# A change to a kernel

A Trainium2 kernel in raw Bass. Each change is traced through the code before it is run; then its result is given, and at the end why.

## The inputs

The reference program's inputs, by name, type and shape:

~~~text
x: float32 [16, 256, 512]
ctx_2048: float32 [16, 256, 512]
L0_xattn_ssm_kernel: float32 [32, 512]
L0_xattn_D: float32 [32]
L0_ffn_router_w: float32 [512, 8]
L0_ffn_Wa: float32 [8, 512, 128]
L0_ffn_Wb: float32 [8, 128, 512]
~~~

## The kernel

This version passes the check below. Parts that the changes do not touch are left out, as marked.

~~~python
from contextlib import ExitStack
import concourse.bass as bass
from concourse import mybir
F32 = mybir.dt.float32
F32R = mybir.dt.float32r
ALU = mybir.AluOpType
ACT = mybir.ActivationFunctionType
AX_X = mybir.AxisListType.X
P = 128
B = 16
HD = 8
H = 32
L = 512
NB = L // P
HALF = 2
BH = B // HALF
CH = HD * BH
REC = 36 * BH
D4 = 3 * CH
D0 = D4 + CH // 2
QREC = REC + 3 * BH
CREC = CH + 3 * BH
NREC = NB * HALF
G = 4
NG = H // G
HEADS = 2
E = 8
RANK = 128
# ... lines 29 to 31 left out
PARTS = [(0, 0), (0, 1), (1, 0)]
TH = HEADS * P
USES = E + HEADS
# ... lines 35 to 37 left out
def head(g, s):
    return g * G + s
def loads(g, s, ring):
    return g * (G // ring) + s // ring + 1
def before(g, s, n):
    return isinstance(g, int) and head(g, s) < n
def exists(g, s):
    return not isinstance(g, int) or 0 <= head(g, s) < H
def half_no(g, j):
    return HEADS * g + j
def half_exists(g, j):
    return not isinstance(g, int) or 0 <= half_no(g, j) < H // HEADS
def half_before(g, j, n):
    return isinstance(g, int) and half_no(g, j) < n
def tile(j, i):
    return (HEADS * j + i) % G
def expert_steps(g, s, r):
    j, p = s // HEADS, s % HEADS * NB + r
# ... lines 56 to 80 stand in the diff
        toep = [sb(f"toep{k}", [P, 2, L], F32R) for k in range(2)]
        csum4 = sb("csum4", [P, NREC, CH // 2])
        csum2 = sb("csum2", [P, NREC, CH // 4])
# ... lines 84 to 92 stand in the diff
        w = sb("w", [P, NREC, REC])
        att = sb("att", [P, NREC, CH])
        kp = w[0:H].rearrange("p n c -> p (n c)")[:, 0:PAD]
# ... lines 96 to 110 stand in the diff
        red = sb("red", [P, 6, HEADS])
        ex = sb("ex", [P, HEADS, E])
# ... lines 113 to 137 stand in the diff
        s_x2, s_mo2, s_dev2, s_ve2 = sem("x2_ready"), sem("mean_steps2"), sem("deviations2"), sem("var_eps2")
        s_rs2, s_nn0, s_nn, s_rl = sem("rstd2_ready"), sem("length_part"), sem("squared_length"), sem("rlength_ready")
        s_res, s_xn, s_xT, s_xev = sem("residual_kept"), sem("xn_ready"), sem("xn_transposed"), sem("xn_high")
# ... lines 141 to 149 stand in the diff
            group(1)
            with eng.Fori(2, NG - 1) as g:
                group(g)
            group(NG - 1)
            group(NG)
        @block.sync
# ... lines 156 to 166 stand in the diff
                if not before(g, s, 2):
                    sp.wait_ge(s_y, NB * (head(g, s) - 1))
                for k in range(2):
                    sp.dma_start(toep[k][:, s % 2, :].bitcast(F32), bass.AP(padded[k].tensor, head(g, s) * PAD + 1, [[1, P], [1, L]]))\
                        .then_inc(s_t[s % 2], 16)
            load_x(0, 0)
            sp.dma_start(cst[:], consts).then_inc(s_const, 16)
            load_c(0, 0)
            sp.dma_start(kp[:, P:PAD], taps).then_inc(s_taps, 16)
            sp.dma_start(skips[:], skip).then_inc(s_taps, 16)
            load_x(0, 1)
            load_c(0, 1)
# ... lines 179 to 198 stand in the diff
                    if exists(g, s + 1):
                        load_toeplitz(g, s + 1)
                    if exists(g, s + 2):
# ... lines 202 to 211 stand in the diff
                k = tile(j, i)
                sp.wait_ge(s_eu, USES * half_no(g, j) + E + i + 1)
                sp.dma_start(out_t[head(g, HEADS * j + i)], res[:, k, :]).then_inc(s_out[k], 16)
            run(sp, group)
            store(NG, -1, 1)
            for i in range(G):
                sp.wait_ge(s_out[i], 16 * NG)
        @block.gpsimd
# ... lines 220 to 231 stand in the diff
                pool.wait_ge(s_cs, 3 * h + 2)
# ... lines 233 to 240 stand in the diff
                for d in (1, 2, 3):
                    nc.gpsimd.tensor_tensor(q[:, :, (d - 1) * CH:d * CH], q[:, :, D0:D0 + CH],
                                            q[:, :, D0 + d * BH:D0 + d * BH + CH], ALU.add).then_inc(s_qs, 1)
                nc.gpsimd.tensor_tensor(q[:, :, D4:D0], q[:, :, D0:D0 + 32], q[:, :, D0 + 32:D0 + 64], ALU.add)\
                    .then_inc(s_qs, 1)
            def lengths(g, s):
# ... lines 247 to 260 stand in the diff
            def group(g):
                for s in range(G):
                    if exists(g, s + 1):
                        prep(g, s + 1)
                    if exists(g, s - 1):
# ... lines 266 to 271 stand in the diff
            def q_out(g, s):
                h = head(g, s)
                act.wait_ge(s_qT, h + 1)
                if not before(g, s, 2):
                    act.wait_ge(s_wt, NB * (h - 1))
                src = t_ps[:].rearrange("p (n c) -> p n c", n=NREC)
                nc.scalar.copy(qs[:, s % 2, :, D0:D0 + CH], src).then_inc(s_qev, 1)
                nc.scalar.copy(qs[:, s % 2, :, REC:QREC], src[:, :, 0:3 * BH]).then_inc(s_qev, 1)
            def moments(row, h, k, total, nmean, dev, steps, done):
                nc.scalar.activation(junk[:], row, ACT.Copy, accum_out=total[:, k:k + 1]).then_inc(steps, 1)
                act.wait_ge(steps, 2 * h + 1)
                nc.scalar.mul(nmean[:, k:k + 1], total[:, k:k + 1], -1.0 / L).then_inc(steps, 1)
                act.wait_ge(steps, 2 * h + 2)
                nc.scalar.activation(junk[:], row, ACT.Square, bias=nmean[:, k:k + 1], accum_out=dev[:, k:k + 1])\
                    .then_inc(done, 1)
            def moments1(g, s):
                h, k = head(g, s), s % 2
                act.wait_ge(s_x[s % G], 16 * loads(g, s, G))
                if not before(g, s, 2):
                    act.wait_ge(s_qn, h - 1)
                if not before(g, s, 3):
                    act.wait_ge(s_dev2, h - 2)
                elif h:
                    act.wait_ge(s_dev1, h)
                moments(x_in[:, s % G, :], h, k, total1, nmean1, dev1, s_mo1, s_dev1)
            def moments2(g, s):
# ... lines 298 to 320 stand in the diff
                    act.wait_ge(s_e, USES * (half_no(g, j) - 2) + E)
                nc.scalar.copy(xn_t[0][:, j % 2, :, i * P:(i + 1) * P], m_ps[:].rearrange("p (c t) -> p c t", c=NB))\
                    .then_inc(s_xev, 1)
            def exponentials(g, j):
                act.wait_ge(s_rt, ROUTE * half_no(g, j) + 3)
                nc.scalar.activation(ex[:], lg[:, 1], ACT.Exp).then_inc(s_ex, 1)
# ... lines 327 to 333 stand in the diff
            def copy_weights(g, j, e):
                u = half_no(g, j)
                act.wait_ge(s_e, USES * u + e + 1)
# ... lines 337 to 342 stand in the diff
            def back(step, g, s, *n):
                if half_exists(g, s // HEADS - 2):
                    step(g, s // HEADS - 2, *n)
            def even_head(g, s):
                if exists(g, s + 1):
                    moments1(g, s + 1)
# ... lines 349 to 371 stand in the diff
                front(exponentials, g, s)
                if exists(g, s + 1):
                    split_pairs(g, s + 1)
                    q_out(g, s + 1)
                front(combine_high, g, s)
# ... lines 377 to 390 stand in the diff
        @block.tensor
        def _(pe):
            def transpose_blocks(out, block_of, done):
                for n in range(NB):
                    turned = pe.matmul(out[:, n * P:(n + 1) * P], block_of(n), ident, start=(n == 0),
                                       stop=(n == NB - 1), is_transpose=True, skip_group_check=True)
                turned.then_inc(done, 1)
            def turn_q(g, s):
                h = head(g, s)
                pe.wait_ge(s_qn, h + 1)
                if not before(g, s, 2):
                    pe.wait_ge(s_x2, h - 1)
                transpose_blocks(t_ps, lambda n: qn[:, n * P:(n + 1) * P], s_qT)
            def convolve(g, s, r):
                h = head(g, s)
                if r == 0:
                    pe.wait_ge(s_t[s % 2], 32 * loads(g, s, 2))
                    pe.wait_ge(s_pair, h + 1)
                if not (before(g, s, 1) and r < 2):
                    pe.wait_ge(s_wt, NB * h + r - 1)
                for f in range(HALF):
                    for n in range(r + 1):
                        for a, b in PARTS:
                            product = pe.matmul(y_ps[r % 2][f][:, 0:REC], toep[a][:, s % 2, (r - n) * P:(r - n + 1) * P],
                                                pair[b][:, s % 2, n * HALF + f, :], start=(n == 0 and (a, b) == PARTS[0]),
                                                stop=(n == r and (a, b) == PARTS[-1]))
                product.then_inc(s_y, 1)
            def turn_attention(g, s):
                h = head(g, s)
                pe.wait_ge(s_sum, SUMS * (h + 1))
                pe.wait_ge(s_qev, 2 * min(h + 2, H) if isinstance(g, int) else 2 * (h + 2))
                transpose_blocks(t_ps, lambda n: att[:, n * HALF:(n + 1) * HALF, :], s_att)
            def turn_x(g, j, i):
                n = half_no(g, j) * HEADS + i
                pe.wait_ge(s_xn, n + 1)
                if i > 0:
# ... lines 427 to 437 stand in the diff
                            product = pe.matmul(m_ps[:, i * E:(i + 1) * E], xn_t[a][:, j % 2, n, i * P:(i + 1) * P],
                                                wr[b][:, n, :], start=(i == 0 and n == 0 and (a, b) == PARTS[0]),
                                                stop=(i == HEADS - 1 and n == NB - 1 and (a, b) == PARTS[-1]),
                                                skip_group_check=True)
                product.then_inc(s_lg, 1)
            def turn_combine(u):
                pe.wait_ge(s_rt, ROUTE * (u + 1))
                for i in range(HEADS):
                    turned = pe.matmul(m_ps[0:E, i * P:(i + 1) * P], comb[:, i, :], ident, start=(i == 0),
                                       stop=(i == HEADS - 1), is_transpose=True, skip_group_check=True)
                turned.then_inc(s_cT, 1)
            def expert_bank(g, j, use):
                if use >= 2 or not half_before(g, j, 1):
                    pe.wait_ge(s_eu, USES * half_no(g, j) + use - 1)
            def hidden(g, j, e):
# ... lines 453 to 462 stand in the diff
                                            stop=(c == NB - 1 and (a, b) == PARTS[-1]), skip_group_check=True)
                product.then_inc(s_e, 1)
# ... lines 465 to 477 stand in the diff
                for what, j, n in expert_steps(g, s, r):
                    if what == "T":
                        turn_x(g, j, n)
                    if what == "L":
                        logits(g, j)
                    if what == "R":
                        turn_combine(half_no(g, j))
                    if what == "S":
                        hidden(g, j, n)
                    if what == "O":
                        outputs(g, j, *n)
            def group(g):
                for s in range(G):
                    for r in range(NB):
                        if exists(g, s):
                            convolve(g, s, r)
                        if r == 1 and exists(g, s - 1):
                            turn_attention(g, s - 1)
                        if r == 2 and exists(g, s + 1):
                            turn_q(g, s + 1)
                        experts(g, s, r)
            pe.wait_ge(s_const, 16)
            turn_q(0, 0)
            run(pe, group)
        @block.vector
        def _(dve):
# ... lines 504 to 542 stand in the diff
                if r == 0:
                    dve.wait_ge(s_qs, NB * (h + 1))
                    if not before(g, s, 1):
                        dve.wait_ge(s_sum, SUMS * h)
                for f in range(HALF):
                    n = r * HALF + f
                    weighted = nc.vector.tensor_tensor(w[:, n, :], y_ps[r % 2][f][:, 0:REC], qs[:, s % 2, n, 0:REC], ALU.mult)
                weighted.then_inc(s_wt, 1)
            def sum_pairs(g, s, part):
                h = head(g, s)
                a = w[:, :, D0:REC]
                a2 = a.rearrange("p n (t c) -> p n t c", t=2)
                first = SUMS * h
                def add(out, in0, in1, after):
                    if after:
                        dve.wait_ge(s_sum, first + after)
                    nc.vector.tensor_tensor(out, in0, in1, ALU.add).then_inc(s_sum, 1)
# ... lines 560 to 583 stand in the diff
                dve.wait_ge(s_rs2, h + 1)
                nc.vector.scalar_tensor_tensor(nn[:, i:i + 1], rstd2[:, i:i + 1], rstd2[:, i:i + 1], dev2[:, i:i + 1],
# ... lines 586 to 598 stand in the diff
                nc.vector.tensor_tensor(xn_t[1][:, j % 2, :, cols], m_ps[:].rearrange("p (c t) -> p c t", c=NB),
                                        xn_t[0][:, j % 2, :, cols].bitcast(F32), ALU.subtract).then_inc(s_xlo, 1)
            def scale_logits(g, j):
                u, k = half_no(g, j), tile(j, 0)
                dve.wait_ge(s_lg, u + 1)
                dve.wait_ge(s_rl, HEADS * (u + 1))
                nc.vector.tensor_tensor(lg[:, 0], m_ps[:, 0:HEADS * E].rearrange("p (i e) -> p i e", i=HEADS),
                                        rlen[:, k:k + HEADS].unsqueeze(2).to_broadcast([P, HEADS, E]), ALU.mult)\
                    .then_inc(s_rt, 1)
            def route(g, j):
# ... lines 609 to 611 left out
                done = [1]
                wide = lambda a: a.unsqueeze(2).to_broadcast([P, HEADS, E])
                lower = preference.unsqueeze(1).to_broadcast([P, HEADS, E])
                def step(ins):
                    done[0] += 1
                    ins.then_inc(s_rt, 1)
                    dve.wait_ge(s_rt, first + done[0])
# ... lines 619 to 630 left out
                step(nc.vector.tensor_tensor(lg[:, 0], lg[:, 3], lg[:, 4], ALU.add))
                dve.wait_ge(s_ex, u + 1)
                step(nc.vector.tensor_tensor(lg[:, 5], ex[:], lg[:, 0], ALU.mult))
                step(nc.vector.reduce_sum(red[:, 4], lg[:, 5], AX_X))
                step(nc.vector.reciprocal(red[:, 5], red[:, 4]))
                step(nc.vector.tensor_tensor(comb[:], lg[:, 5], wide(red[:, 5]), ALU.mult))
            def combine_low(g, j):
                u = half_no(g, j)
                dve.wait_ge(s_cH, u + 1)
                nc.vector.tensor_tensor(comb_t[32:32 + E, :], m_ps[0:E, 0:TH], comb_t[0:E, :].bitcast(F32), ALU.subtract)\
# ... lines 641 to 647 stand in the diff
                dve.wait_ge(s_e, USES * half_no(g, j) + E + i + 1)
                dve.wait_ge(s_res, head(g, HEADS * j + i) + 1)
                nc.vector.tensor_tensor(res[:, k, :], e_ps[i][:], res[:, k, :], ALU.add).then_inc(s_eu, 1)
            nc.vector.memset(kp[:, 0:P], 0.0)
            dve.wait_ge(s_taps, 32)
            nc.vector.tensor_tensor(kp[:, P:P + 1], kp[:, P:P + 1], skips[:], ALU.add).then_inc(s_padd, 1)
            dve.wait_ge(s_padd, 1)
            nc.vector.tensor_copy(kpp[0], kp).then_inc(s_padd, 1)
# ... lines 656 to 665 stand in the diff
            def back(step, g, s, *n):
                if half_exists(g, s // HEADS - 2):
                    step(g, s // HEADS - 2, *n)
            def even_head(g, s):
                this, following, preceding = exists(g, s), exists(g, s + 1), exists(g, s - 1)
                if following:
                    var_eps(head(g, s + 1), (s + 1) % 2, dev1, ve1, s_dev1, s_ve1)
                if preceding:
                    sum_pairs(g, s - 1, 2)
                if this:
                    weigh(g, s, 0)
# ... lines 677 to 704 stand in the diff
                back(weigh_hidden, g, s, 6)
                if this:
                    sum_pairs(g, s, 1)
                back(weigh_hidden, g, s, 7)
                front(xn_low, g, s, 1)
            def odd_head(g, s):
                this, following, preceding = exists(g, s), exists(g, s + 1), exists(g, s - 1)
                if following:
# ... lines 713 to 729 stand in the diff
                if this:
                    weigh(g, s, 2)
                back(finish, g, s, 0)
                if following:
                    split_pairs(g, s + 1)
                front(combine_low, g, s)
# ... lines 736 to 738 left out
                    sum_pairs(g, s, 1)
                back(finish, g, s, 1)
# ... lines 741 to 755 stand in the diff
    import concourse.bacc as bacc
    from concourse.bass_utils import run_bass_kernel_spmd
    x_t = np.asarray(x).reshape(HALF, BH, H, HD, L).transpose(2, 0, 3, 1, 4).reshape(H, P, L)
    c = np.asarray(ctx_2048).reshape(HALF, BH, H, HD, NB, P)[..., ::-1].transpose(2, 5, 4, 0, 3, 1)
# ... lines 760 to 766 stand in the diff
           "w_r": np.asarray(L0_ffn_router_w), "w_a": np.asarray(L0_ffn_Wa), "w_b": np.asarray(L0_ffn_Wb),
           "consts": consts, "select": select}
    nc = bacc.Bacc("TRN2", target_bir_lowering=False, num_devices=1)
    arrays, args = {}, []
    for name, a in ins.items():
        a = np.ascontiguousarray(a)
        arrays[f"in_{name}_dram"] = a
        args.append(nc.dram_tensor(f"in_{name}_dram", a.shape, mybir.dt.from_np(a.dtype), kind="ExternalInput").ap())
    args.append(nc.dram_tensor("out_dram", [H, P, L], F32, kind="ExternalOutput").ap())
# ... lines 776 to 779 left out
~~~

## The check

Each version is built for the chip and then run in the instruction-level simulator with its race detector on. The run must end, and the outputs must be finite and agree with the reference within bounds. A version can fail by a data race, a semaphore race, a deadlock, NaN or inf, wrong values, a read of memory that it has not written, or a refusal by the build. The simulator fills memory that was never written with NaN and refuses most reads of bytes that still belong to an earlier tile.

## Change 1, to the kernel above

~~~diff
--- before.py
+++ after.py
@@ -56,25 +56,29 @@
     back = [(what, j - 2, n) for what, n in BACK[p]] if half_exists(g, j - 2) else []
     front = [(what, j - 1, n) for what, n in FRONT[p]] if half_exists(g, j - 1) else []
     return back + front
-SUMS = 10
+SUMS = 9
 ROUTE = 17
 def build(nc, x_t, c_t, taps, skip, w_r, w_a, w_b, consts, select, out_t):
     padded = [nc.dram_tensor(f"padded_taps_{part}", [H, PAD], F32, kind="Internal").ap() for part in ("high", "low")]
     with ExitStack() as ctx:
         def sb(name, shape, dt=F32):
             return ctx.enter_context(nc.sbuf_tensor(name, shape, dt))
+        def parts(name, shape):
+            high = sb(name + "_high", shape, F32R)
+            place = nc.sbuf_base
+            low = sb(name + "_low", shape, F32R)
+            return (high, low), nc.alloc_sbuf_tensor_at(name, shape, F32, offset=place)
         def sem(name):
             return ctx.enter_context(nc.semaphore(name))
         def bank(name):
             return ctx.enter_context(nc.psum_tensor(name, [P, 512], F32))
         cst = sb("cst", [P, P + E])
         ident, preference = cst[:, 0:P], cst[:, P:P + E]
-        sel = sb("sel", [40, E, P], F32R)
+        ones_f, ones = sb("ones_f", [40, E]), sb("ones", [40, E], F32R)
         minus_half = sb("minus_half", [P, G])
-        wa = [sb(f"wa{k}", [P, NB, E, RANK], F32R) for k in range(2)]
-        wb = sb("wb", [P, E, L])
-        wr_f = sb("wr_f", [P, NB, E])
-        wr = [sb(f"wr{k}", [P, NB, E], F32R) for k in range(2)]
+        wa, wa_f = parts("wa", [P, NB, E, RANK])
+        wb, wb_f = parts("wb", [P, E, L])
+        wr, wr_f = parts("wr", [P, NB, E])
         skips = sb("skips", [H, 1])
         x_in = sb("x_in", [P, G, L])
         c_in = sb("c_in", [P, 2, NREC, CREC])
@@ -84,9 +88,7 @@
         half = sb("half", [P, NREC, BH])
         csum1 = sb("csum1", [P, NREC, BH])
         csum = sb("csum", [P, NREC, BH])
-        cdiff = sb("cdiff", [P, NREC, CH])
-        prod = sb("prod", [P, NREC, REC])
-        pair = [sb(f"pair{k}", [P, 2, NREC, REC], F32R) for k in range(2)]
+        pair, prod = parts("pair", [P, 2, NREC, REC])
         kpp = [pair[k][0:H, 1].rearrange("p n c -> p (n c)")[:, 0:PAD] for k in range(2)]
         qn = sb("qn", [P, L])
         qs = sb("qs", [P, 2, NREC, QREC])
@@ -96,15 +98,14 @@
         junk = sb("junk", [P, L])
         total1, nmean1, dev1 = sb("total1", [P, 2]), sb("nmean1", [P, 2]), sb("dev1", [P, 2])
         ve1 = sb("ve1", [P, 2])
-        rstd1 = sb("rstd1", [P, 2])
-        x2 = sb("x2", [P, G, L])
+        rstd1, shift1 = sb("rstd1", [P, 2]), sb("shift1", [P, 2])
         total2, nmean2, dev2 = sb("total2", [P, G]), sb("nmean2", [P, G]), sb("dev2", [P, G])
         ve2 = sb("ve2", [P, G])
-        rstd2 = sb("rstd2", [P, G])
+        rstd2, shift2 = sb("rstd2", [P, G]), sb("shift2", [P, G])
         nn = sb("nn", [P, G])
         nn2 = sb("nn2", [P, G])
         rlen = sb("rlen", [P, G])
-        xn = sb("xn", [P, 2, L])
+        xn = sb("xn", [P, L])
         xn_t = [sb(f"xn_t{k}", [P, 2, NB, TH], F32R) for k in range(2)]
         res = sb("res", [P, G, L])
         lg = sb("lg", [P, 6, HEADS, E])
@@ -113,25 +114,24 @@
         comb = sb("comb", [P, HEADS, E])
         comb_t = sb("comb_t", [40, TH], F32R)
         cw = sb("cw", [P, 2, TH])
-        hs = sb("hs", [P, E, TH])
-        wa_f = hs[:].rearrange("p e t -> p (e t)")
-        sel_f = res[0:40].rearrange("p i l -> p (i l)")[:, 0:E * P]
+        hs, hw = parts("hidden", [P, E, TH])
         y_ps = [[bank(f"y{i}{f}") for f in range(HALF)] for i in range(2)]
         t_ps = bank("t_ps")
         m_ps = bank("m_ps")
         e_ps = [bank("e0"), bank("e1")]
-        s_const, s_w, s_taps = sem("const_loaded"), sem("weights_loaded"), sem("taps_loaded")
+        s_const, s_taps = sem("const_loaded"), sem("taps_loaded")
         s_pad0, s_padd, s_padw = sem("pad_zeroed"), sem("padded_steps"), sem("padded_written")
-        s_stage, s_wah, s_wal = sem("weights_staged"), sem("weights_high"), sem("weights_low")
-        s_wrh, s_wrl = sem("router_high"), sem("router_low")
-        s_wb = sem("output_weights_loaded")
+        s_stage, s_high, s_low = sem("weights_staged"), sem("weights_high"), sem("weights_low")
+        s_ones, s_sel = sem("ones_loaded"), sem("ones_rounded")
         s_x = [sem(f"x_loaded{i}") for i in range(G)]
         s_c = [sem(f"c_loaded{i}") for i in range(2)]
         s_t = [sem(f"toep_loaded{i}") for i in range(2)]
-        s_sel, s_selr, s_half = sem("comb_rows_zeroed"), sem("select_rounded"), sem("minus_half_ready")
+        s_zero, s_half = sem("comb_rows_zeroed"), sem("halves_ready")
         s_mo1, s_dev1, s_ve1, s_rstd1 = sem("mean_steps1"), sem("deviations1"), sem("var_eps1"), sem("rstd1_ready")
         s_cs, s_csum, s_cd, s_pair = sem("channel_sum_steps"), sem("channel_sum"), sem("channel_diff"), sem("pairs_ready")
         s_prod, s_ph = sem("products"), sem("pairs_high")
+        s_sh1, s_sh2 = sem("shift1_ready"), sem("shift2_ready")
+        s_d23 = sem("part_sums")
         s_qn, s_qT, s_qev, s_qs = sem("q_normed"), sem("q_transposed"), sem("q_evacuated"), sem("q_sums")
         s_y, s_wt = sem("conv_done"), sem("weighted")
         s_sum, s_att = sem("sum_steps"), sem("att_transposed")
@@ -141,9 +141,12 @@
         s_xlo = sem("xn_low")
         s_lg, s_rt, s_ex = sem("logits"), sem("routing_steps"), sem("exp_done")
         s_cT, s_cH, s_cL = sem("combine_transposed"), sem("combine_high"), sem("combine_low")
-        s_cc = sem("combine_copied")
+        s_cc, s_hh, s_hl = sem("combine_copied"), sem("hidden_high"), sem("hidden_low")
         s_e, s_eu = sem("expert_done"), sem("expert_used")
         s_out = [sem(f"stored{i}") for i in range(G)]
+        weights = [[k[:] for k in (*wr, wr_f)]] + [[k[:, c] for k in (*wa, wa_f)] for c in range(NB)]
+        weights += [[k[:, n:n + E // 2] for k in (*wb, wb_f)] for n in (0, E // 2)]
+        WEIGHTS = [(0, 1), (2, 3), (4,), (5, 6)]
         block = ctx.enter_context(nc.Block())
         def run(eng, group):
             group(0)
@@ -156,11 +159,12 @@
         def _(sp):
             def load_x(g, s):
                 if not before(g, s, G):
-                    sp.wait_ge(s_x2, head(g, s - G) + 1)
+                    sp.wait_ge(s_res, head(g, s) - G + 1)
+                    sp.wait_ge(s_xn, head(g, s) - G + 1)
                 sp.dma_start(x_in[:, s % G, :], x_t[head(g, s)]).then_inc(s_x[s % G], 16)
             def load_c(g, s):
                 if not before(g, s, 2):
-                    sp.wait_ge(s_prod, 2 * (head(g, s) - 1))
+                    sp.wait_ge(s_prod, head(g, s) - 1)
                 sp.dma_start(c_in[:, s % 2], c_t[head(g, s)].rearrange("p (n c) -> p n c", n=NREC))\
                     .then_inc(s_c[s % 2], 16)
             def load_toeplitz(g, s):
@@ -179,20 +183,15 @@
             sp.wait_ge(s_padd, 3)
             for k in range(2):
                 sp.dma_start(padded[k], kpp[k].bitcast(F32)).then_inc(s_padw, 16)
-            load_x(0, 2)
-            sp.dma_start(sel_f, select).then_inc(s_w, 16)
-            sp.dma_start(wr_f[:], w_r.rearrange("(c p) e -> p c e", p=P)).then_inc(s_w, 16)
+            sp.dma_start(ones_f[:], select).then_inc(s_ones, 16)
+            sp.dma_start(wr_f[:], w_r.rearrange("(c p) e -> p c e", p=P)).then_inc(s_stage, 16)
             sp.wait_ge(s_padw, 32)
             load_toeplitz(0, 0)
-            def stage(k):
-                if k:
-                    sp.wait_ge(s_wal, k)
-                for n in range(2):
-                    sp.dma_start(wa_f[:, n * E * RANK:(n + 1) * E * RANK].rearrange("p (e n) -> p e n", e=E),
-                                 w_a[:, (2 * k + n) * P:(2 * k + n + 1) * P, :].rearrange("e p n -> p e n"))\
-                        .then_inc(s_stage, 16)
-            stage(0)
-            sp.dma_start(wb[:], w_b.rearrange("e p n -> p e n")).then_inc(s_wb, 16)
+            for c in range(NB):
+                sp.dma_start(wa_f[:, c], w_a[:, c * P:(c + 1) * P, :].rearrange("e p n -> p e n")).then_inc(s_stage, 16)
+            for n in range(2):
+                part = slice(n * E // 2, (n + 1) * E // 2)
+                sp.dma_start(wb_f[:, part], w_b[part].rearrange("e p n -> p e n")).then_inc(s_stage, 16)
             def group(g):
                 for s in range(G):
                     j = s // HEADS
@@ -202,10 +201,8 @@
                         load_c(g, s + 2)
                     if s % HEADS == 0 and half_exists(g, j - 3):
                         store(g, j - 3, 1)
-                    if exists(g, s + 3):
-                        load_x(g, s + 3)
-                    if before(g, s, 2) and s == 1:
-                        stage(1)
+                    if exists(g, s + 2):
+                        load_x(g, s + 2)
                     if s % HEADS == 1 and half_exists(g, j - 2):
                         store(g, j - 2, 0)
             def store(g, j, i):
@@ -220,12 +217,14 @@
         def _(pool):
             def power(out, base, done):
                 nc.gpsimd.tensor_tensor(out, base, minus_half[:, 0:1], ALU.pow).then_inc(done, 1)
+            def shift(out, nmean, rstd, done):
+                nc.gpsimd.tensor_tensor(out, nmean, rstd, ALU.mult).then_inc(done, 1)
             def prep(g, s):
-                h = head(g, s)
-                pool.wait_ge(s_c[s % 2], 16 * loads(g, s, 2))
+                h, k = head(g, s), s % 2
+                pool.wait_ge(s_c[k], 16 * loads(g, s, 2))
                 if not before(g, s, 1):
                     pool.wait_ge(s_cd, h)
-                c = c_in[:, s % 2]
+                c = c_in[:, k]
                 nc.gpsimd.tensor_tensor(csum4[:], c[:, :, 0:32], c[:, :, 32:64], ALU.add).then_inc(s_cs, 1)
                 pool.wait_ge(s_cs, 3 * h + 1)
                 nc.gpsimd.tensor_tensor(csum2[:], csum4[:, :, 0:16], csum4[:, :, 16:32], ALU.add).then_inc(s_cs, 1)
@@ -233,8 +232,19 @@
                 nc.gpsimd.tensor_tensor(csum1[:], csum2[:, :, 0:8], csum2[:, :, 8:16], ALU.add).then_inc(s_cs, 1)
                 pool.wait_ge(s_cs, 3 * h + 3)
                 nc.gpsimd.tensor_tensor(csum[:], csum1[:], half[:], ALU.mult).then_inc(s_csum, 1)
+                pool.wait_ge(s_csum, h + 1)
+                if not before(g, s, 2):
+                    pool.wait_ge(s_y, NB * (h - 1))
+                elif s == 1:
+                    pool.wait_ge(s_padw, 32)
+                nc.gpsimd.tensor_tensor(
+                    prod[:, k, :, D0:REC].rearrange("p n (k b) -> p n k b", b=BH),
+                    c[:, :, 0:CH].rearrange("p n (k b) -> p n k b", b=BH),
+                    csum[:].unsqueeze(2).to_broadcast([P, NREC, HD, BH]), ALU.subtract).then_inc(s_cd, 1)
                 pool.wait_ge(s_ve1, h + 1)
-                power(rstd1[:, s % 2:s % 2 + 1], ve1[:, s % 2:s % 2 + 1], s_rstd1)
+                power(rstd1[:, k:k + 1], ve1[:, k:k + 1], s_rstd1)
+                pool.wait_ge(s_rstd1, h + 1)
+                shift(shift1[:, k:k + 1], nmean1[:, k:k + 1], rstd1[:, k:k + 1], s_sh1)
             def q_sums(g, s):
                 pool.wait_ge(s_qev, 2 * head(g, s) + 2)
                 q = qs[:, s % 2]
@@ -247,14 +257,22 @@
                 h, i = head(g, s), s % G
                 pool.wait_ge(s_ve2, h + 1)
                 power(rstd2[:, i:i + 1], ve2[:, i:i + 1], s_rs2)
+                pool.wait_ge(s_rs2, h + 1)
+                shift(shift2[:, i:i + 1], nmean2[:, i:i + 1], rstd2[:, i:i + 1], s_sh2)
                 pool.wait_ge(s_nn, h + 1)
                 j = s // HEADS
                 if not half_before(g, j, 2):
                     pool.wait_ge(s_rt, ROUTE * (half_no(g, j) - 2) + 1)
                 power(rlen[:, i:i + 1], nn2[:, i:i + 1], s_rl)
+            def part_sums(g, s):
+                h = head(g, s)
+                pool.wait_ge(s_wt, NB * (h + 1))
+                if not before(g, s, 1):
+                    pool.wait_ge(s_att, h)
+                nc.gpsimd.tensor_tensor(att[:], w[:, :, CH:2 * CH], w[:, :, 2 * CH:D4], ALU.add).then_inc(s_d23, 1)
             nc.gpsimd.memset(minus_half[:], -0.5).then_inc(s_half, 1)
             nc.gpsimd.memset(half[:], 0.5).then_inc(s_half, 1)
-            nc.gpsimd.memset(comb_t[:].bitcast(F32), 0.0).then_inc(s_sel, 1)
+            nc.gpsimd.memset(comb_t[:].bitcast(F32), 0.0).then_inc(s_zero, 1)
             pool.wait_ge(s_half, 2)
             prep(0, 0)
             q_sums(0, 0)
@@ -266,6 +284,8 @@
                         lengths(g, s - 1)
                     if exists(g, s + 1):
                         q_sums(g, s + 1)
+                    if exists(g, s):
+                        part_sums(g, s)
             run(pool, group)
         @block.scalar
         def _(act):
@@ -298,23 +318,31 @@
                 h, i = head(g, s), s % G
                 act.wait_ge(s_x2, h + 1)
                 act.wait_ge(s_dev1, min(h + 3, H) if isinstance(g, int) else h + 3)
-                moments(x2[:, i, :], h, i, total2, nmean2, dev2, s_mo2, s_dev2)
+                moments(x_in[:, i, :], h, i, total2, nmean2, dev2, s_mo2, s_dev2)
             def split_pairs(g, s):
                 h, k = head(g, s), s % 2
-                act.wait_ge(s_prod, 2 * (h + 1))
-                if not before(g, s, 2):
-                    act.wait_ge(s_y, NB * (h - 1))
-                elif s == 1:
-                    act.wait_ge(s_padw, 32)
-                nc.scalar.copy(pair[0][:, k], prod[:]).then_inc(s_ph, 1)
+                act.wait_ge(s_prod, h + 1)
+                nc.scalar.copy(pair[0][:, k], prod[:, k]).then_inc(s_ph, 1)
+            def norm(out, row, rstd, shift, done):
+                nc.scalar.activation(out, row, ACT.Identity, bias=shift, scale=rstd).then_inc(done, 1)
+            def norm_q(g, s):
+                h, k = head(g, s), s % 2
+                act.wait_ge(s_sh1, h + 1)
+                if not before(g, s, 1):
+                    act.wait_ge(s_qT, h)
+                norm(qn[:], x_in[:, s % G, :], rstd1[:, k:k + 1], shift1[:, k:k + 1], s_qn)
+            def norm_x(g, j, i):
+                k, n = tile(j, i), half_no(g, j) * HEADS + i
+                act.wait_ge(s_sh2, n + 1)
+                if not (half_before(g, j, 1) and i == 0):
+                    act.wait_ge(s_xT, n)
+                norm(xn[:], x_in[:, k, :], rstd2[:, k:k + 1], shift2[:, k:k + 1], s_xn)
             def keep(g, j, i):
                 k, n = tile(j, i), head(g, HEADS * j + i)
                 act.wait_ge(s_x2, n + 1)
-                if half_before(g, j, 2):
-                    act.wait_ge(s_selr, 1)
-                else:
+                if not half_before(g, j, 2):
                     act.wait_ge(s_out[k], 16 * (g + j // 2))
-                nc.scalar.copy(res[:, k, :], x2[:, k, :]).then_inc(s_res, 1)
+                nc.scalar.copy(res[:, k, :], x_in[:, k, :]).then_inc(s_res, 1)
             def xn_out(g, j, i):
                 act.wait_ge(s_xT, half_no(g, j) * HEADS + i + 1)
                 if not half_before(g, j, 2):
@@ -327,7 +355,7 @@
             def combine_high(g, j):
                 act.wait_ge(s_cT, half_no(g, j) + 1)
                 if half_before(g, j, 1):
-                    act.wait_ge(s_sel, 1)
+                    act.wait_ge(s_zero, 1)
                 else:
                     act.wait_ge(s_e, USES * (half_no(g, j) - 1) + E)
                 nc.scalar.copy(comb_t[0:E, :], m_ps[0:E, 0:TH]).then_inc(s_cH, 1)
@@ -337,6 +365,9 @@
                 if e >= 2:
                     act.wait_ge(s_eu, USES * u + e - 1)
                 nc.scalar.copy(cw[:, e % 2, :], e_ps[e % 2][:, TH:2 * TH]).then_inc(s_cc, 1)
+            def hidden_high(g, j, e):
+                act.wait_ge(s_eu, USES * half_no(g, j) + e + 2)
+                nc.scalar.copy(hs[0][:, e:e + 2, :], hw[:, e:e + 2, :]).then_inc(s_hh, 1)
             def front(step, g, s, *n):
                 if half_exists(g, s // HEADS - 1):
                     step(g, s // HEADS - 1, *n)
@@ -349,23 +380,32 @@
                 back(copy_weights, g, s, 0)
                 back(copy_weights, g, s, 1)
                 front(keep, g, s, 0)
+                if exists(g, s + 1):
+                    norm_q(g, s + 1)
                 if exists(g, s - 1):
                     moments2(g, s - 1)
+                back(hidden_high, g, s, 0)
                 back(copy_weights, g, s, 2)
                 back(copy_weights, g, s, 3)
+                front(norm_x, g, s, 0)
                 if exists(g, s + 1):
                     q_out(g, s + 1)
+                back(hidden_high, g, s, 2)
                 back(copy_weights, g, s, 4)
                 if exists(g, s + 1):
                     split_pairs(g, s + 1)
                 back(copy_weights, g, s, 5)
                 front(xn_out, g, s, 0)
+                front(norm_x, g, s, 1)
+                back(hidden_high, g, s, 4)
                 back(copy_weights, g, s, 6)
                 back(copy_weights, g, s, 7)
                 front(xn_out, g, s, 1)
             def odd_head(g, s):
+                back(hidden_high, g, s, 6)
                 if exists(g, s + 1):
                     moments1(g, s + 1)
+                    norm_q(g, s + 1)
                 if exists(g, s - 1):
                     moments2(g, s - 1)
                 front(keep, g, s, 1)
@@ -377,14 +417,14 @@
             def group(g):
                 for s in range(G):
                     (odd_head if s % HEADS else even_head)(g, s)
-                    if before(g, s, 2):
-                        act.wait_ge(s_stage, 32 * (s + 1))
-                        nc.scalar.copy(wa[0][:, 2 * s:2 * s + 2].rearrange("p n e r -> p (n e r)"), wa_f).then_inc(s_wah, 1)
-                    if before(g, s, 2) and s == 1:
-                        act.wait_ge(s_w, 32)
-                        nc.scalar.copy(sel[:].rearrange("p e m -> p (e m)"), sel_f).then_inc(s_selr, 1)
-                        nc.scalar.copy(wr[0][:], wr_f[:]).then_inc(s_wrh, 1)
+                    if before(g, s, 1):
+                        act.wait_ge(s_ones, 16)
+                        nc.scalar.copy(ones[:], ones_f[:]).then_inc(s_sel, 1)
+                    for k in WEIGHTS[s] if before(g, s, G) else ():
+                        act.wait_ge(s_stage, 16 * (k + 1))
+                        nc.scalar.copy(weights[k][0], weights[k][2]).then_inc(s_high, 1)
             moments1(0, 0)
+            norm_q(0, 0)
             split_pairs(0, 0)
             q_out(0, 0)
             run(act, group)
@@ -427,11 +467,11 @@
                     pe.wait_ge(s_xlo, n)
                 elif not half_before(g, j, 1):
                     pe.wait_ge(s_cL, half_no(g, j))
-                transpose_blocks(m_ps, lambda b: xn[:, i, b * P:(b + 1) * P], s_xT)
+                transpose_blocks(m_ps, lambda b: xn[:, b * P:(b + 1) * P], s_xT)
             def logits(g, j):
                 pe.wait_ge(s_xlo, HEADS * (half_no(g, j) + 1))
                 if half_before(g, j, 1):
-                    pe.wait_ge(s_wrl, 1)
+                    pe.wait_ge(s_low, 1)
                 for i in range(HEADS):
                     for n in range(NB):
                         for a, b in PARTS:
@@ -453,10 +493,10 @@
                 if e == 0:
                     pe.wait_ge(s_cL, half_no(g, j) + 1)
                     if half_before(g, j, 1):
-                        pe.wait_ge(s_selr, 1)
-                        pe.wait_ge(s_wal, 2)
+                        pe.wait_ge(s_sel, 1)
+                        pe.wait_ge(s_low, len(weights))
                 expert_bank(g, j, e)
-                pe.matmul(e_ps[e % 2][:, TH:2 * TH], sel[:, e, :], comb_t[:], start=True, stop=False, skip_group_check=True)
+                pe.matmul(e_ps[e % 2][:, TH:2 * TH], ones[:, e:e + 1].to_broadcast([40, P]), comb_t[:], start=True, stop=False, skip_group_check=True)
                 for c in range(NB):
                     for a, b in PARTS:
                         product = pe.matmul(e_ps[e % 2][:, 0:TH], wa[a][:, c, e, :], xn_t[b][:, j % 2, c, :], start=False,
@@ -465,13 +505,13 @@
             def outputs(g, j, i, part):
                 if part == 0:
                     expert_bank(g, j, E + i)
-                    if half_before(g, j, 1) and i == 0:
-                        pe.wait_ge(s_wb, 16)
-                elif i == 0:
-                    pe.wait_ge(s_eu, USES * half_no(g, j) + E)
-                for e in range(part * E // 2, (part + 1) * E // 2):
-                    product = pe.matmul(e_ps[i][:], hs[:, e, i * P:(i + 1) * P], wb[:, e, :],
-                                        start=(e == 0), stop=(e == E - 1))
+                if i == 0:
+                    pe.wait_ge(s_hl, E // 2 * half_no(g, j) + E // 4 * (part + 1))
+                experts = range(part * E // 2, (part + 1) * E // 2)
+                for e in experts:
+                    for a, b in PARTS:
+                        product = pe.matmul(e_ps[i][:], hs[a][:, e, i * P:(i + 1) * P], wb[b][:, e, :],
+                                            start=(e == 0 and (a, b) == PARTS[0]), stop=(e == E - 1 and (a, b) == PARTS[-1]))
                 if part == 1:
                     product.then_inc(s_e, 1)
             def experts(g, s, r):
@@ -504,39 +544,29 @@
             def var_eps(h, k, dev, ve, s_dev, s_ve):
                 dve.wait_ge(s_dev, h + 1)
                 nc.vector.tensor_scalar(ve[:, k:k + 1], dev[:, k:k + 1], 1.0 / L, EPS, ALU.mult, ALU.add).then_inc(s_ve, 1)
-            def norm_q(g, s):
-                h, k = head(g, s), s % 2
-                dve.wait_ge(s_rstd1, h + 1)
-                if not before(g, s, 1):
-                    dve.wait_ge(s_qT, h)
-                nc.vector.tensor_scalar(qn[:], x_in[:, s % G, :], nmean1[:, k:k + 1], rstd1[:, k:k + 1],
-                                        ALU.add, ALU.mult).then_inc(s_qn, 1)
-            def products_by_one(g, s):
+            def products_1(g, s):
+                if before(g, s, 2) and s == 1:
+                    dve.wait_ge(s_padw, 32)
+                dve.wait_ge(s_c[s % 2], 16 * loads(g, s, 2))
+                product(s, 1)
+                product(s, 2)
+            def product(s, d):
+                c = c_in[:, s % 2]
+                nc.vector.tensor_tensor(prod[:, s % 2, :, (d - 1) * CH:d * CH], c[:, :, 0:CH],
+                                        c[:, :, d * BH:d * BH + CH], ALU.mult)
+            def products_2(g, s):
                 h = head(g, s)
-                c = c_in[:, s % 2]
-                dve.wait_ge(s_csum, h + 1)
-                if not before(g, s, 1):
-                    dve.wait_ge(s_pair, h)
-                nc.vector.tensor_tensor(
-                    cdiff[:].rearrange("p n (k b) -> p n k b", b=BH), c[:, :, 0:CH].rearrange("p n (k b) -> p n k b", b=BH),
-                    csum[:].unsqueeze(2).to_broadcast([P, NREC, HD, BH]), ALU.subtract).then_inc(s_cd, 1)
-                product(c, 1)
-            def product(c, d):
-                return nc.vector.tensor_tensor(prod[:, :, (d - 1) * CH:d * CH], c[:, :, 0:CH],
-                                               c[:, :, d * BH:d * BH + CH], ALU.mult)
-            def products(g, s):
-                h = head(g, s)
-                c = c_in[:, s % 2]
-                product(c, 2)
-                product(c, 3)
-                nc.vector.tensor_tensor(prod[:, :, D4:D0], c[:, :, 0:32], c[:, :, 32:64], ALU.mult).then_inc(s_prod, 1)
+                c, p = c_in[:, s % 2], prod[:, s % 2]
+                product(s, 3)
+                nc.vector.tensor_tensor(p[:, :, D4:D0], c[:, :, 0:32], c[:, :, 32:64], ALU.mult)
                 dve.wait_ge(s_cd, h + 1)
-                nc.vector.scalar_tensor_tensor(prod[:, :, D0:REC], cdiff[:], 2.0, c[:, :, 0:CH], ALU.mult, ALU.mult)\
+                nc.vector.scalar_tensor_tensor(p[:, :, D0:REC], p[:, :, D0:REC], 2.0, c[:, :, 0:CH], ALU.mult, ALU.mult)\
                     .then_inc(s_prod, 1)
             def split_pairs(g, s):
                 h, k = head(g, s), s % 2
                 dve.wait_ge(s_ph, h + 1)
-                nc.vector.tensor_tensor(pair[1][:, k], prod[:], pair[0][:, k].bitcast(F32), ALU.subtract).then_inc(s_pair, 1)
+                nc.vector.tensor_tensor(pair[1][:, k], prod[:, k], pair[0][:, k].bitcast(F32), ALU.subtract)\
+                    .then_inc(s_pair, 1)
             def weigh(g, s, r):
                 h = head(g, s)
                 dve.wait_ge(s_y, NB * h + r + 1)
@@ -560,24 +590,19 @@
                 if part == 0:
                     dve.wait_ge(s_wt, NB * (h + 1))
                     add(a, a, w[:, :, 0:CH], 0)
-                    if not before(g, s, 1):
-                        dve.wait_ge(s_att, h)
-                    add(att[:], w[:, :, CH:2 * CH], w[:, :, 2 * CH:D4], 0)
+                    add(a2, a2, w[:, :, D4:D0].unsqueeze(2).to_broadcast([P, NREC, 2, CH // 2]), 1)
                 if part == 1:
-                    add(a2, a2, w[:, :, D4:D0].unsqueeze(2).to_broadcast([P, NREC, 2, CH // 2]), 1)
-                    add(a, a, att[:], 3)
+                    dve.wait_ge(s_d23, h + 1)
+                    add(a, a, att[:], 2)
                 for d in {0: (), 1: (1,), 2: (2, 3)}[part]:
-                    k, lo, after = d * BH, (d - 1) * CH, 2 * d + 2
+                    k, lo, after = d * BH, (d - 1) * CH, 2 * d + 1
                     out = att[:] if d == 3 else a
                     add(out[:, :, k:CH], a[:, :, k:CH], w[:, :, lo:lo + CH - k], after)
                     add(out[:, :, 0:k], a[:, :, 0:k], w[:, :, lo + CH - k:lo + CH], after)
             def residual(g, s):
                 h, i = head(g, s), s % G
                 dve.wait_ge(s_att, h + 1)
-                if not before(g, s, G):
-                    dve.wait_ge(s_res, h - G + 1)
-                nc.vector.tensor_tensor(x2[:, i, :], t_ps[:], x_in[:, i, :], ALU.add).then_inc(s_x2, 1)
-                dve.wait_ge(s_x2, h + 1)
+                nc.vector.tensor_tensor(x_in[:, i, :], t_ps[:], x_in[:, i, :], ALU.add).then_inc(s_x2, 1)
             def lengths(g, s):
                 h, i = head(g, s), s % G
                 var_eps(h, i, dev2, ve2, s_dev2, s_ve2)
@@ -586,13 +611,6 @@
                                                ALU.mult, ALU.mult).then_inc(s_nn0, 1)
                 dve.wait_ge(s_nn0, h + 1)
                 nc.vector.tensor_scalar(nn2[:, i:i + 1], nn[:, i:i + 1], 1e-24, None, ALU.max).then_inc(s_nn, 1)
-            def norm_x(g, j, i):
-                k, n = tile(j, i), head(g, HEADS * j + i)
-                dve.wait_ge(s_rs2, n + 1)
-                if not half_before(g, j, 1):
-                    dve.wait_ge(s_xT, n - 1)
-                nc.vector.tensor_scalar(xn[:, i, :], x2[:, k, :], nmean2[:, k:k + 1], rstd2[:, k:k + 1],
-                                        ALU.add, ALU.mult).then_inc(s_xn, 1)
             def xn_low(g, j, i):
                 dve.wait_ge(s_xev, HEADS * half_no(g, j) + i + 1)
                 cols = slice(i * P, (i + 1) * P)
@@ -641,7 +659,7 @@
                     .then_inc(s_cL, 1)
             def weigh_hidden(g, j, e):
                 dve.wait_ge(s_cc, E * half_no(g, j) + e + 1)
-                nc.vector.tensor_tensor(hs[:, e, :], e_ps[e % 2][:, 0:TH], cw[:, e % 2, :], ALU.mult)\
+                nc.vector.tensor_tensor(hw[:, e, :], e_ps[e % 2][:, 0:TH], cw[:, e % 2, :], ALU.mult)\
                     .then_inc(s_eu, 1)
             def finish(g, j, i):
                 k = tile(j, i)
@@ -656,10 +674,13 @@
             dve.wait_ge(s_padd, 2)
             nc.vector.tensor_tensor(kpp[1], kp, kpp[0].bitcast(F32), ALU.subtract).then_inc(s_padd, 1)
             var_eps(0, 0, dev1, ve1, s_dev1, s_ve1)
-            norm_q(0, 0)
-            products_by_one(0, 0)
-            products(0, 0)
+            products_1(0, 0)
+            products_2(0, 0)
             split_pairs(0, 0)
+            def hidden_low(g, j, e):
+                dve.wait_ge(s_hh, E // 2 * half_no(g, j) + e // 2 + 1)
+                nc.vector.tensor_tensor(hs[1][:, e:e + 2, :], hw[:, e:e + 2, :],
+                                        hs[0][:, e:e + 2, :].bitcast(F32), ALU.subtract).then_inc(s_hl, 1)
             def front(step, g, s, *n):
                 if half_exists(g, s // HEADS - 1):
                     step(g, s // HEADS - 1, *n)
@@ -677,28 +698,27 @@
                 back(weigh_hidden, g, s, 0)
                 back(weigh_hidden, g, s, 1)
                 if following:
-                    norm_q(g, s + 1)
+                    products_1(g, s + 1)
                 if preceding:
                     residual(g, s - 1)
-                if following:
-                    products_by_one(g, s + 1)
+                back(hidden_low, g, s, 0)
                 back(weigh_hidden, g, s, 2)
                 if this:
                     weigh(g, s, 1)
                 back(weigh_hidden, g, s, 3)
                 if following:
-                    products(g, s + 1)
+                    products_2(g, s + 1)
                 if preceding:
                     lengths(g, s - 1)
-                front(norm_x, g, s, 0)
                 if this:
                     weigh(g, s, 2)
+                back(hidden_low, g, s, 2)
                 back(weigh_hidden, g, s, 4)
-                front(norm_x, g, s, 1)
                 if following:
                     split_pairs(g, s + 1)
                 back(weigh_hidden, g, s, 5)
                 front(xn_low, g, s, 0)
+                back(hidden_low, g, s, 4)
                 if this:
                     weigh(g, s, 3)
                     sum_pairs(g, s, 0)
@@ -713,17 +733,17 @@
                     var_eps(head(g, s + 1), (s + 1) % 2, dev1, ve1, s_dev1, s_ve1)
                 if preceding:
                     sum_pairs(g, s - 1, 2)
+                back(hidden_low, g, s, 6)
                 if this:
                     weigh(g, s, 0)
                 if following:
-                    norm_q(g, s + 1)
-                    products_by_one(g, s + 1)
+                    products_1(g, s + 1)
                 if preceding:
                     residual(g, s - 1)
                 if this:
                     weigh(g, s, 1)
                 if following:
-                    products(g, s + 1)
+                    products_2(g, s + 1)
                 if preceding:
                     lengths(g, s - 1)
                 front(route, g, s)
@@ -741,15 +761,10 @@
             def group(g):
                 for s in range(G):
                     (odd_head if s % HEADS else even_head)(g, s)
-                    if before(g, s, 3) and s in (1, 2):
-                        dve.wait_ge(s_wah, s)
-                        part = slice(2 * s - 2, 2 * s)
-                        nc.vector.tensor_tensor(wa[1][:, part].rearrange("p n e r -> p (n e r)"), wa_f,
-                                                wa[0][:, part].rearrange("p n e r -> p (n e r)").bitcast(F32),
-                                                ALU.subtract).then_inc(s_wal, 1)
-                    if before(g, s, 2) and s == 1:
-                        dve.wait_ge(s_wrh, 1)
-                        nc.vector.tensor_tensor(wr[1][:], wr_f[:], wr[0][:].bitcast(F32), ALU.subtract).then_inc(s_wrl, 1)
+                    for k in WEIGHTS[s] if before(g, s, G) else ():
+                        dve.wait_ge(s_high, k + 1)
+                        high, low, whole = weights[k]
+                        nc.vector.tensor_tensor(low, whole, high.bitcast(F32), ALU.subtract).then_inc(s_low, 1)
             run(dve, group)
 def kernel(x, ctx_2048, L0_xattn_ssm_kernel, L0_xattn_D, L0_ffn_router_w, L0_ffn_Wa, L0_ffn_Wb):
     import numpy as np
@@ -760,7 +775,7 @@
     c_t = np.concatenate([c, c[:, :, :, :, 0:3]], axis=4).reshape(H, P, NREC * CREC)
     consts = np.concatenate([np.eye(P, dtype=np.float32),
                              np.tile(np.arange(E, 0, -1, dtype=np.float32), (P, 1))], axis=1)
-    select = np.zeros((40, E, P), np.float32)
+    select = np.zeros((40, E), np.float32)
     for e in range(E):
         select[e, e] = select[32 + e, e] = 1.0
     ins = {"x_t": x_t, "c_t": c_t, "taps": np.asarray(L0_xattn_ssm_kernel), "skip": np.asarray(L0_xattn_D).reshape(H, 1),
~~~

### Trace

1. Hunks in order.
- SUMS 10 to 9. `parts` makes high, low and an F32 alias of low.
- `sel` becomes `ones` [40, E]; wa, wb, wr, pair/prod and hs/hw come from `parts`; cdiff and x2 go; xn has one slot; shift1/shift2 are new.
- New semaphores: s_stage, s_high, s_low, s_ones, s_sel, s_zero, s_sh1, s_sh2, s_d23, s_hh, s_hl. The `weights` list has 1 + 4 + 2 = 7 entries.
- SP: load_x waits on s_res and s_xn and runs two heads ahead; load_c waits on s_prod; seven staging DMAs are issued.
- Pool: the difference goes into prod, plus `shift` and `part_sums`.
- ACT: norm_q, norm_x, hidden_high and weight copies.
- PE: broadcast `ones`, three-part outputs, s_hl waits.
- DVE: products_1/products_2, in-place residual, hidden_low, weight remainders.
- Host: select is [40, E].

2. Space per partition. Added: second wb 16384, second hidden 8192. Removed: sel 4096, prod 9216, cdiff 2048, x2 8192, xn 2048. The total falls by about 1 KiB, so space is no concern. The subtract `low = whole - high` reads and writes the same addresses element for element.

3. Sum counts. Part 0 gives 2 increments; part 1 waits first+2 and gives a third; d=1 waits 3 and reaches 5; d=2 waits 5 and reaches 7; d=3 waits 7 and reaches 9. SUMS is 9, so `turn_attention` waits for the right value. Pool writes att after `pool.wait_ge(s_att, h)`, and DVE reads it after `dve.wait_ge(s_d23, h + 1)`. The next weigh overwrites w after DVE has seen s_d23, so Pool's read of w is covered.

4. prod now lies on pair[1]. Does DVE's `products_1` for head h overwrite what PE reads for head h-2? It carries no s_y wait. For h=5 it runs in step 4, after `weigh(g, s, 0)`, which waits s_y >= 17; convolve of head 3 ended at 16. Covered. Pool's D0:REC write waits s_y >= NB*(h-1) itself. For head 1 the kpp bytes are read by the padded DMAs; both DVE and Pool wait s_padw 32. ACT's pair[0] write follows s_prod, hence both of those.
The in-place scalar_tensor_tensor follows s_cd >= h+1. Its increment also stands for the unsignalled products before it on the same engine. D0:REC is 288-224 = 64 columns, matching CH.

5. c_in reuse: load of head h waits s_prod >= h-1, meaning head h-2 is finished; Pool's reads precede s_cd, which DVE awaited. Closed.

6. x_in in place. norm_q(h) reads x_in on ACT and residual(h) writes it on DVE after s_att; PE reached turn_attention(h) only after turn_q(h), which waited s_qn. Load of head 4 waits s_res >= 1 and s_xn >= 1; moments2(0) comes before s_sh2 and so before norm_x(0). Head 31 follows the same formula. The single xn is guarded by `act.wait_ge(s_xT, n)`.

7. Cycle hunt, step h even. ACT: moments1(h+1), copies 0 and 1, keep, norm_q(h+1), moments2(h-1), hidden_high 0. norm_q needs s_sh1 from Pool prep(h+1), which needs s_y NB*h and s_ve1, both available. moments2 needs residual(h-1), which on DVE follows weigh_hidden 0 and 1, whose copies ACT already issued. hidden_low 4 on DVE waits for hidden_high 4, after norm_x(1); that needs shift2(h-1), which Pool issues after DVE's lengths(h-1), and turn_x(0). sum_pairs part 1 waits for part_sums(h), after q_sums(h+1), which needs q_out(h+1), issued earlier on ACT. In step 3 load_x(5) waits keep(1), in the same step, before anything needs head 5. No cycle is visible; the tables BACK and FRONT are left out, so PE's exact expert slots are not checked.

8. `ones[:, e:e + 1].to_broadcast([40, P])` as stationary has 40 rows and step 0 along the free dimension. Partitions still come from dim 0. It yields the old selection: column e is one in rows e and 32+e, all others zero.

9. Hidden counts: hidden_low increments s_hl four times a half; outputs waits 4u+2 for part 0 and 4u+4 for part 1. PARTS reads hs[0] and hs[1], both covered, since hidden_low itself waited s_hh.

10. Weight staging. SP issues `sp.dma_start(wr_f[:], ...).then_inc(s_stage, 16)`, waits only on s_padw and whatever load_toeplitz(0, 0) needs, then issues four wa_f DMAs and two wb_f DMAs, each `.then_inc(s_stage, 16)`, with no wait between. Seven DMAs total 112. ACT waits `act.wait_ge(s_stage, 16 * (k + 1))`: at step 0 for 16 and 32, at step 1 for 48 and 64, at step 2 for 80, at step 3 for 96 and 112.
Can 16 be reached by anything but wr_f? The DMA page of the Trainium skill says that a DMA's increments come from up to 16 engines finishing independently, that completion is not FIFO per issuing engine, and that two DMAs in flight on one semaphore let a later DMA's early increments fill an earlier one's count. For k=1, the value 32 can be made of wr_f's 16, most of wa_f[0] and some of wa_f[1]. Nothing holds wa_f[1] back until ACT has passed the wait. So the wait for 32 can be met by different increments; only 112 is a full total.
The old code issued two staging DMAs, waited for both (32), and issued the next pair only after `sp.wait_ge(s_wal, k)`. That wait was removed with `stage`.

11. Do the other DMA semaphores share this? s_x, s_c and s_out have one per slot; s_t is waited at full pairs; s_padw and s_taps at full totals of 32; s_ones has one DMA. Only s_stage is awaited at partial totals with later DMAs in flight.

12. Weighing. Values, space, aliases and the visible wait order hold. The s_stage waits are ambiguous on every run, since the seven DMAs are issued without a wait among them, and a copy could read weights not yet landed. The forecast is a semaphore race, first met at ACT's staging waits at the end of head 0.

Verdict before the run: it fails with a semaphore race (chance of passing: 10 in 100).

### Result

The version failed with a semaphore race.

~~~text
SemaphoreRace: Activation (I-994) waits for semaphore $105 weights_staged >= 32, which can be met by SP (I-72) (incremented it to 32) and also by SP (I-77) (incremented it to 112): on hardware the wait may pass after either.
~~~

## Trying a fix

Step 10 found this fault. The message's wait for `weights_staged >= 32` is ACT's at `k = 1`; SP's I-72 brings the count to 32, and I-77, the last of seven staging DMAs, to 112. Each DMA needs its own semaphore; waiting for 112 everywhere would discard the staged order.

~~~diff
--- before.py
+++ after.py
@@ -122,5 +122,6 @@
         s_const, s_taps = sem("const_loaded"), sem("taps_loaded")
         s_pad0, s_padd, s_padw = sem("pad_zeroed"), sem("padded_steps"), sem("padded_written")
-        s_stage, s_high, s_low = sem("weights_staged"), sem("weights_high"), sem("weights_low")
+        s_stage = [sem(f"weights_staged{k}") for k in range(NB + 3)]
+        s_high, s_low = sem("weights_high"), sem("weights_low")
         s_ones, s_sel = sem("ones_loaded"), sem("ones_rounded")
         s_x = [sem(f"x_loaded{i}") for i in range(G)]
@@ -185,12 +186,12 @@
                 sp.dma_start(padded[k], kpp[k].bitcast(F32)).then_inc(s_padw, 16)
             sp.dma_start(ones_f[:], select).then_inc(s_ones, 16)
-            sp.dma_start(wr_f[:], w_r.rearrange("(c p) e -> p c e", p=P)).then_inc(s_stage, 16)
+            sp.dma_start(wr_f[:], w_r.rearrange("(c p) e -> p c e", p=P)).then_inc(s_stage[0], 16)
             sp.wait_ge(s_padw, 32)
             load_toeplitz(0, 0)
             for c in range(NB):
-                sp.dma_start(wa_f[:, c], w_a[:, c * P:(c + 1) * P, :].rearrange("e p n -> p e n")).then_inc(s_stage, 16)
+                sp.dma_start(wa_f[:, c], w_a[:, c * P:(c + 1) * P, :].rearrange("e p n -> p e n")).then_inc(s_stage[c + 1], 16)
             for n in range(2):
                 part = slice(n * E // 2, (n + 1) * E // 2)
-                sp.dma_start(wb_f[:, part], w_b[part].rearrange("e p n -> p e n")).then_inc(s_stage, 16)
+                sp.dma_start(wb_f[:, part], w_b[part].rearrange("e p n -> p e n")).then_inc(s_stage[NB + 1 + n], 16)
             def group(g):
                 for s in range(G):
@@ -422,5 +423,5 @@
                         nc.scalar.copy(ones[:], ones_f[:]).then_inc(s_sel, 1)
                     for k in WEIGHTS[s] if before(g, s, G) else ():
-                        act.wait_ge(s_stage, 16 * (k + 1))
+                        act.wait_ge(s_stage[k], 16)
                         nc.scalar.copy(weights[k][0], weights[k][2]).then_inc(s_high, 1)
             moments1(0, 0)
~~~

Each of the seven semaphores gets one increment of 16, so ACT's wait at `k` can be met only by the DMA that fills `weights[k]`. Indices 0, 1 to 4 and 5 to 6 match the list. DVE still follows through `s_high`. Six semaphores are added. The remaining risk is a fault hidden until now, such as the expert order in the unprinted tables or the broadcast stationary operand; a pass is likely. Chance of passing: 82 in 100.

The patched version passed the check.

The pass confirms that one semaphore per staging DMA closes the race and that no second fault shows in the check; the patched version was not run on a chip. The patch cures the fault. All seven loads may still be in flight together and ACT still waits for them one by one, so no overlap and no part of the change is given up. It costs six more semaphores, and the printed code shows no other place to mend. The try's "Each DMA needs its own semaphore" is stricter than the rule: a shared semaphore is also safe where SP waits for the full count so far before it issues the next load on it, though the staging loads would then no longer be in flight together.

## Why change 1 failed

The deciding rule is in the DMA page of the Trainium skill. Up to 16 engines post a DMA's increments independently, so a later DMA's early increments can fill an earlier one's count.

A chip would be harmed: ACT could copy part of `wa_f[:, 0]` before it landed. Wrong output on a chip was not shown by any run.

Before the change, `stage` held its second pair of loads behind `sp.wait_ge(s_wal, k)`, so the wait for 32 counted a full pair.

The trace in hindsight. The forecast was right. Step 10 decided it, and step 12 placed the failure at the end of head 0, where k=1 runs.

Step 1 is false in "New semaphores: s_stage" and in listing `s_sel` there. Both names existed before. `s_stage` kept its label `weights_staged`, and `s_sel` moved from `comb_rows_zeroed` to `ones_rounded`.

Step 12's "issued without a wait among them" is false as worded: `sp.wait_ge(s_padw, 32)` stands after the `wr_f` load. It does not wait for any staging load, so the finding holds. Its "The s_stage waits are ambiguous" is too wide: the run shows only the wait for 32 to be ambiguous, since ACT's wait for 16 before it was not reported, and, as step 10 says, the wait for 112 counts every staging load.

The patched version's pass settles, for the simulator, the doubts over space, the `parts` aliases, the in-place `x_in` and the broadcast `ones`. It also settles the order of expert slots, which step 7 left open because the BACK and FRONT tables are left out.

To carry over. When a change puts several DMAs on one semaphore or removes the wait between them, check at each wait that every increment it does not count is ordered after the wait, or after the increments that it counts. Where one is ordered after neither, and no other wait has shown the counted loads landed, the count does not show which load landed.
